# A change to a kernel

A Trainium2 kernel in raw Bass. Each change is traced through the code before it is run; then its result is given, and at the end why.

## The inputs

From the reference program:

~~~python
kernel_name = 'mk_vit_tower_d1_tok_img1024_r4_8afc2c'
~~~

The reference program's inputs, by name, type and shape:

~~~text
x: float32 [64, 3, 96, 96]
L0_tok_ln1_w: float32 [768]
L0_tok_ln1_b: float32 [768]
L0_tok_lin_w: float32 [768, 256]
L0_tok_lin_b: float32 [256]
L0_tok_ln2_w: float32 [256]
L0_tok_ln2_b: float32 [256]
L0_tok_pos_embedding: float32 [1, 37, 256]
L0_tok_cls_token: float32 [1, 1, 256]
L0_attn_Wq: float32 [256, 256]
L0_attn_bq: float32 [256]
L0_attn_Wk: float32 [256, 256]
L0_attn_bk: float32 [256]
L0_attn_Wv: float32 [256, 256]
L0_attn_bv: float32 [256]
L0_attn_Wo: float32 [256, 256]
L0_attn_bo: float32 [256]
L0_ffn_Wg: float32 [256, 1024]
L0_ffn_bg: float32 [1024]
L0_ffn_Wu: float32 [256, 1024]
L0_ffn_bu: float32 [1024]
L0_ffn_Wd: float32 [1024, 256]
L0_ffn_bd: float32 [256]
L0_ffn_Wq: float32 [256, 512]
L0_ffn_keys: float32 [4, 64, 2, 64]
L0_ffn_down_embed: float32 [1024, 256]
L0_ffn_up_embed: float32 [1024, 256]
~~~

## The kernel

This version passes the check below. Parts that the changes do not touch are left out, as marked.

~~~python
from contextlib import ExitStack
import concourse.bass as bass
from concourse import mybir
F32 = mybir.dt.float32
F32R = mybir.dt.float32r
BF16 = mybir.dt.bfloat16
ALU = mybir.AluOpType
ACT = mybir.ActivationFunctionType
AX = mybir.AxisListType.X
B, CH, IMG, P = 64, 3, 96, 16
NP_ = (IMG // P) ** 2
S = NP_ + 1
PD = P * P * CH
D = 256
H, DK = 16, 16
G = 3
R = G * S
C = R + 1
NA = -(-B // G)
KP = PD // 128
KG = 2
KD = D // 128
HC = H // KD
HB = H // 4
QR = 32
# ... lines 26 to 32 left out
PW = 2 * 128
PH, NK, RET = 4, 64, 64
# ... lines 35 to 39 left out
def late(t, n):
    return not isinstance(t, int) or t >= n
def steps(engine, body, n, ahead, behind):
    first = -ahead
# ... lines 44 to 53 left out
def tile_at(j, u, k):
    q = u + k
    return 2 * j + q, j + q // 2, q % 2
def vit_tower(nc, I, out, h1_dram):
    with ExitStack() as ctx:
        def sb(name, shape, dt=F32):
            return ctx.enter_context(nc.sbuf_tensor(name, shape, dt))
        def sem(name):
# ... lines 62 to 69 stand in the diff
        eps = sb("eps", [128, 1])
        mhalf = sb("mhalf", [128, 1])
# ... lines 72 to 76 left out
        simw_hi = sb("simw_hi", [128, KD, 2 * PH * NK], F32R)
        simw_lo = sb("simw_lo", [128, KD, 2 * PH * NK], F32R)
        h1 = sb("h1", [C, 2, D])
        w_lin = sem("w_lin")
        w_a = sem("w_a")
        w_sim = sem("w_sim")
        w_b = sem("w_b")
        w_b2 = sem("w_b2")
        w_b3 = sem("w_b3")
        const_f = sem("const_f")
# ... lines 87 to 105 stand in the diff
        wide_lo = sem("wide_lo")
        simw_ps = sem("simw_ps")
# ... lines 108 to 120 left out
        grid = sb("grid", [128, PH, T8, T8])
        best = sb("best", [128, PH, T8])
        rel = sb("rel", [128, PH, T8])
        neg_m = sb("neg_m", [128, PH])
        neg_lse = sb("neg_lse", [128, PH])
        with ExitStack() as cp:
            def sp_(name, shape, dt=F32):
# ... lines 128 to 139 stand in the diff
        wu_lo = sb("wu_lo", [128, KD, F], F32R)
        wg_hi = sb("wg_hi", [128, KD, F], F32R)
# ... lines 142 to 144 left out
        ps_x = ps("ps_x", [128, 512])
        ps_yl = ps("ps_yl", [128, 2, 512])
        ps_y = ps_yl[:, 0, :]
        ps_l = ps_yl[:, 1, :]
        ps_o = ps("ps_o", [128, 512])
        ps_s = ps("ps_s", [128, 4, 512])
        ps_m, ps_e, ps_out = ps_x, ps_yl, ps_o
# ... lines 152 to 163 left out
        def by_feature(pe, ps, w_hi, w_lo, c):
            p, half = c // 2, c % 2
            w = width(p)
            for i in range(HM):
                m = half * HM + i
                cols = slice(m * 128, (m + 1) * 128)
                dst = ps[:, i // 2, (i % 2) * PW:(i % 2) * PW + w]
# ... lines 171 to 201 left out
        def similarities(pe, t):
            p, cols = t // 2, slice(t % 2 * 128, t % 2 * 128 + 128)
# ... lines 204 to 215 left out
        def round_hfT(act, p):
# ... lines 217 to 221 left out
            act.activation(hfT_hi[:, p % 2, :, 0:w], by_k(ps_m, w), ACT.Copy).then_inc(q["hi_ready"], 1)
        def split_hfT(dve, p):
            w = width(p)
            dve.wait_ge(q["hi_ready"], p + 1)
            dve.tensor_tensor(hfT_lo[:, p % 2, :, 0:w], by_k(ps_m, w), hfT_hi[:, p % 2, :, 0:w],
                              ALU.subtract).then_inc(q["lo_ready"], 1)
        def copy_sims(act, t):
            act.wait_ge(q["sim_ps"], t + 1)
            if t >= 2:
                act.wait_ge(q["pair_ready"], PH * (t - 1))
            act.activation(sims[:, t % 2, :, :, :].rearrange("p a b c -> p (a b c)"), ps_m[:, :],
                           ACT.Copy).then_inc(q["sims_ready"], 1)
# ... lines 234 to 243 left out
        def scale_shift_f(pool, t):
# ... lines 245 to 250 left out
            pool.tensor_tensor(neg_mean[:, :], mvf[:, v, 0:1], minus_one[:, :], ALU.mult).then_inc(q["negmean_ready"], 1)
            pool.tensor_tensor(vef[:, :], mvf[:, v, 1:2], eps[:, :], ALU.add).then_inc(q["vef_ready"], 1)
# ... lines 253 to 256 left out
            pool.tensor_tensor(shift[:, v:v + 1], neg_mean[:, :], rstdf[:, v:v + 1],
                               ALU.mult).then_inc(q["shift_ready"], 1)
# ... lines 259 to 270 left out
        def top_pairs(dve, t):
            dve.wait_ge(q["top_ready"], t + 1)
            dve.tensor_tensor(grid[:, :, :, :],
                              top[:, 0, :, :].unsqueeze(3).to_broadcast([128, PH, T8, T8]),
                              top[:, 1, :, :].unsqueeze(2).to_broadcast([128, PH, T8, T8]),
                              ALU.add).then_inc(q["grid_ready"], 1)
# ... lines 277 to 281 left out
        def relative(dve, t):
            dve.wait_ge(q["best_ready"], t + 1)
            dve.tensor_scalar(neg_m[:, :], best[:, :, 0], -1.0, None, ALU.mult).then_inc(q["negm_ready"], 1)
            dve.tensor_tensor(rel[:, :, :], best[:, :, :],
                              best[:, :, 0:1].to_broadcast([128, PH, T8]),
                              ALU.subtract).then_inc(q["rel_ready"], 1)
        with ExitStack() as ca:
            def sa(name, shape, dt=F32):
                return ca.enter_context(nc.sbuf_tensor(name, shape, dt))
# ... lines 291 to 296 stand in the diff
            wq = sa("wq", [128, KD, D])
            wk = sa("wk", [128, KD, D])
            wv = sa("wv", [128, KD, D])
            wo = sa("wo", [128, KD, D])
            bv = sa("bv", [C, D])
            bo = sa("bo", [C, D])
            mask_b = sa("mask_b", [128, 2 * C + 2 * HB * C], BF16)
            simw = sa("simw", [128, KD, 2 * PH * NK])
# ... lines 305 to 315 left out
            mv1 = sa("mv1", [C, 2, 2])
# ... lines 317 to 319 left out
            rstd = sa("rstd", [C, 3, 2])
# ... lines 321 to 344 left out
            mv2_ready = sem("mv2_ready")
            st3_ready = sem("st3_ready")
# ... lines 347 to 352 stand in the diff
            xT_ready = sem("xT_ready")
            lin_ps = sem("lin_ps")
            y_ready = sem("y_ready")
# ... lines 356 to 368 left out
            mask_zero = sem("mask_zero")
# ... lines 370 to 377 left out
            rden_ready = sem("rden_ready")
            oT_ready = sem("oT_ready")
# ... lines 380 to 409 stand in the diff
            def _(sp):
                def load_x(t, j, u):
                    if late(t, 2):
                        sp.wait_ge(st1_ready, t - 1)
                    sp.dma_start(xin[:, u, :], I["x"][t, :, :]).then_inc(x_loaded[u], 16)
                def load_xT(t, j, u):
                    if late(t, 2):
                        sp.wait_ge(xT_ready, t - 1)
                    sp.dma_start(xT[:, u, :, :], I["xT"][t, :, :, :]).then_inc(xT_loaded[u], 16)
                def store(t, j, u):
                    sp.wait_ge(h1_ready, t + 1)
                    if isinstance(t, int) and t == NA - 1:
                        new = B - (NA - 1) * G
                        sp.dma_start(h1_dram[(B - new) * S:B * S, :],
                                     h1[R - new * S:R, u, :]).then_inc(h1_stored[u], 16)
                    else:
                        sp.dma_start(h1_dram[bass.ds(t * R, R), :], h1[0:R, u, :]).then_inc(h1_stored[u], 16)
                def body(j, u, has):
# ... lines 428 to 432 left out
                    if has(3) and not has(4):
                        for v in (0, 1):
                            sp.wait_ge(h1_stored[v], 16 * (3 - v))
                        for v in range(4):
                            sp.dma_start(hx[:, v, :], h1_dram[v * 128:(v + 1) * 128, :]).then_inc(h_loaded[v], 16)
# ... lines 438 to 455 stand in the diff
                for r in range(H // HB):
                    sp.dma_start(diag[C:C + 4, r * HB:(r + 1) * HB, :],
                                 mask_b[0:4, 2 * C + HB * C:2 * C + 2 * HB * C]
                                 .rearrange("p (a b) -> p a b", a=HB)).then_inc(mask_moved, 16)
                sp.wait_ge(const_c, 1)
                sp.dma_start(sum_lhs[C:C + 4, :], mask_b[0:4, C:2 * C]).then_inc(mask_moved, 16)
                load_x(3, 1, 1)
                load_xT(3, 1, 1)
                for dst, src in loads_b:
                    sp.dma_start(dst, src).then_inc(w_b2, 16)
                steps(sp, body, NA, 4, 1)
# ... lines 467 to 476 stand in the diff
                pool.memset(minus_one[:, :], -1.0).then_inc(const_f, 1)
                pool.wait_ge(const_f, 3)
                def make_rstd(k, t, var, dst, done):
                    if late(t, 1):
                        pool.wait_ge(done, t)
                    pool.tensor_tensor(ve[:, k, :], var, eps[0:C, :], ALU.add).then_inc(ve_ready[k], 1)
                    pool.wait_ge(ve_ready[k], t + 1)
                    pool.tensor_tensor(dst, ve[:, k, :], mhalf[0:C, :], ALU.pow).then_inc(done, 1)
                def rstd_x(t, j, u):
                    pool.wait_ge(mv1_ready, t + 1)
# ... lines 487 to 492 stand in the diff
                        pool.wait_ge(h_ready, t - 1)
                    make_rstd(1, t, mv2[:, u, 1:2], rstd[:, 1, u:u + 1], rstd2_ready)
                def scale_shift_h(t, j, u):
                    pool.wait_ge(mv3_ready, t + 1)
                    if late(t, 1):
                        pool.wait_ge(hn_ready, t)
                        pool.wait_ge(shift3_ready, t)
                    pool.tensor_tensor(neg_mu3[:, :], mv3[:, u, 0:1], minus_one[0:C, :],
                                       ALU.mult).then_inc(negmu3_ready, 1)
# ... lines 502 to 504 left out
                    pool.tensor_tensor(shift3[:, u:u + 1], neg_mu3[:, :], rstd[:, 2, u:u + 1],
                                       ALU.mult).then_inc(shift3_ready, 1)
                def residual_base(t, j, u):
                    if not late(t, 1):
                        pool.wait_ge(w_a, n_loads_a)
# ... lines 510 to 512 left out
                    pool.tensor_tensor(hb[:, u, :], h[:, u, :], bo[:, :], ALU.add).then_inc(hb_ready, 1)
                def diagonals(t, b):
                    heads = slice(b * HB, (b + 1) * HB)
                    pool.wait_ge(max_ready, 4 * t + b + 1)
                    pool.tensor_tensor(diag[0:C, heads, :],
                                       nident[:, :].unsqueeze(1).to_broadcast([C, HB, C]),
                                       mx[:, heads].unsqueeze(2).to_broadcast([C, HB, C]),
                                       ALU.mult).then_inc(diag_ready, 1)
# ... lines 521 to 540 left out
            def _(dve):
# ... lines 542 to 545 left out
                    dve.memset(ones_eo[:, e, e * DK:(e + 1) * DK], 1.0).then_inc(heads_ready, 1)
                def fold_gain():
# ... lines 548 to 564 stand in the diff
                    dve.tensor_tensor(bq_even_odd[:, :, :], bq[:, :].unsqueeze(2).to_broadcast([128, KD, 2]),
                                      parity[:, :].unsqueeze(1).to_broadcast([128, KD, 2]),
# ... lines 567 to 575 stand in the diff
                    dve.tensor_tensor(pos_add[:, :], pos_add[:, :], pos[:, :], ALU.add).then_inc(pos_ready, 1)
# ... lines 577 to 581 left out
                def normaliser(t, j, u):
                    dve.wait_ge(pv_ps, t + 1)
                    dve.reciprocal(rden[:, :, :],
                                   ps_o[:, KD * C:2 * KD * C].rearrange("p (k c) -> p k c", k=KD)).then_inc(rden_ready, 1)
                def normalise(t, j, u):
                    dve.wait_ge(rden_ready, t + 1)
                    dve.tensor_tensor(oT[:, :, :], ps_o[:, 0:KD * C].rearrange("p (k c) -> p k c", k=KD),
                                      rden[:, :, :], ALU.mult).then_inc(oT_ready, 1)
# ... lines 590 to 597 left out
                def residual(t, j, u):
                    dve.wait_ge(wo_ps, t + 1)
                    dve.wait_ge(hb_ready, t + 1)
                    if late(t, 2):
# ... lines 602 to 604 left out
                    dve.tensor_tensor(h1[:, u, :], ps_o[0:C, 0:D], hb[:, u, :], ALU.add).then_inc(h1_ready, 1)
                def stats1(t, j, u):
                    dve.wait_ge(x_loaded[u], 16 * (j + 1))
# ... lines 608 to 619 stand in the diff
                    dve.wait_ge(xT_hi_ready, t + 1)
                    if late(t, 1):
                        dve.wait_ge(lin_ps, t)
                    if not isinstance(t, int):
                        dve.wait_ge(st3_ready, t)
                    dve.tensor_tensor(xT_lo[:, :, :], xT[:, u, :, :], xT_hi[:, :, :],
                                      ALU.subtract).then_inc(xT_ready, 1)
                def weigh(t, j, u):
# ... lines 628 to 630 left out
                    dve.scalar_tensor_tensor(yw[:, :], y[:, :], mv2[:, u, 0:1], ln2_w[:, :],
                                             ALU.subtract, ALU.mult).then_inc(yw_ready, 1)
                def tokens(t, j, u):
# ... lines 634 to 638 left out
                    dve.scalar_tensor_tensor(h[:, u, :], yw[:, :], rstd[:, 1, u:u + 1], pos_add[:, :],
                                             ALU.mult, ALU.add).then_inc(h_ready, 1)
                    dve.wait_ge(h_ready, t + 1)
                    dve.bn_stats(st3[:, u, :], h[:, u, :]).then_inc(st3_ready, 1)
                def values(t, j, u):
                    dve.wait_ge(v_ps, t + 1)
                    dve.tensor_tensor(v_eo[:, u, :, :].rearrange("p h (e d) -> p h e d", e=2)[:, :, :, 0:DK],
                                      ps_l[0:C, 0:D].rearrange("p (h e d) -> p h e d", e=2, d=DK),
                                      bv[:, :].rearrange("p (h e d) -> p h e d", e=2, d=DK),
                                      ALU.add).then_inc(v_ready, 1)
                def low_simw():
                    dve.wait_ge(simw_hi_ready, 1)
                    dve.tensor_tensor(simw_lo[:, :, :], simw[:, :, :], simw_hi[:, :, :],
                                      ALU.subtract).then_inc(simw_ready, 1)
                def low_wide(n, lo, w, hi):
                    dve.wait_ge(wide_hi, n + 1)
                    dve.tensor_tensor(lo[:, :, :], w[:, :, :], hi[:, :, :], ALU.subtract).then_inc(wide_lo, 1)
                def body(j, u, has):
# ... lines 657 to 669 stand in the diff
                        split_hfT(dve, 0)
                    if has(-1):
                        normaliser(*tile_at(j, u, -1))
                        normalise(*tile_at(j, u, -1))
# ... lines 674 to 681 stand in the diff
                        values(*tile_at(j, u, 1))
# ... lines 683 to 704 left out
            def _(act):
                def norm3(t, j, u):
                    act.wait_ge(shift3_ready, t + 1)
                    act.activation(hn[:, :], h[:, u, :], ACT.Identity, bias=shift3[:, u:u + 1],
                                   scale=rstd[:, 2, u:u + 1]).then_inc(hn_ready, 1)
                def round_xT(t, j, u):
                    act.wait_ge(xT_loaded[u], 16 * (j + 1))
                    if late(t, 1):
                        act.wait_ge(lin_ps, t)
# ... lines 714 to 729 stand in the diff
                                   ACT.Copy).then_inc(hnT_ready, 1)
                def copy_k(t, j, u):
                    if not late(t, 1):
                        act.wait_ge(w_a, n_loads_a)
# ... lines 734 to 746 left out
                def copy_q(t, j, u):
                    act.wait_ge(q_ps, t + 1)
                    for c in range(KD):
                        for e in range(2):
                            i = act.activation(q_eo[:, c, e, :], ps_y[:, c * C:(c + 1) * C], ACT.Identity,
                                               bias=bq_even_odd[:, c, e:e + 1], scale=parity[:, e:e + 1])
                    i.then_inc(q_ready, 1)
                def body(j, u, has):
                    if has(1):
                        norm3(*tile_at(j, u, 1))
                    if has(3):
# ... lines 758 to 763 stand in the diff
                        copy_k(*tile_at(j, u, 1))
# ... lines 765 to 776 left out
                    if has(1) and not has(2):
# ... lines 778 to 814 stand in the diff
                    if late(t, 1):
                        pe.wait_ge(p_ready, t)
                    for c in range(KD):
                        for e in range(2):
                            for r in range(NQ):
                                s = 2 * c + e
                                pe.matmul(ps_s[0:C, r, s * C:(s + 1) * C], q_eo[r * QR:(r + 1) * QR, c, e, :],
# ... lines 822 to 831 left out
                def scores(t, j, u):
                    for c in range(KD):
                        for r in range(NQ):
                            if c == 0:
                                pe.wait_ge(max_ready, 4 * t + r + 1)
                            pe.matmul(ps_s[0:C, r, 2 * c * C:2 * (c + 1) * C], kT[r * QR:(r + 1) * QR, c, :],
                                      q_eo[r * QR:(r + 1) * QR, c, :, :], start=c == 0, stop=False)
                def transpose_hn(t, j, u):
                    pe.wait_ge(hn_ready, t + 1)
                    if late(t, 1):
                        pe.wait_ge(q_ready, t)
                    for k in range(KD):
# ... lines 844 to 849 stand in the diff
                                  start=False, stop=True).then_inc(st_ps, 1)
                def project_v(t, j, u, late_y):
                    pe.wait_ge(hnT_ready, t + 1)
                    if not late(t, 1):
                        pe.wait_ge(w_a, n_loads_a)
                    pe.wait_ge(y_ready, late_y)
# ... lines 856 to 864 left out
                def project_q(t, j, u):
                    for m in range(KD):
                        for k in range(KD):
                            i = pe.matmul(ps_y[:, m * C:(m + 1) * C], wq[:, k, m * 128:(m + 1) * 128], hnT[:, k, :],
                                          start=k == 0, stop=k == KD - 1)
                    i.then_inc(q_ps, 1)
# ... lines 871 to 879 stand in the diff
                    if late(t, 2):
                        pe.wait_ge(v_ready, t - 1)
                    elif late(t, 1):
                        pe.wait_ge(y_ready, t)
# ... lines 884 to 889 stand in the diff
                    i.then_inc(lin_ps, 1)
                def weighted_values(t, j, u):
                    pe.wait_ge(p_ready, t + 1)
                    pe.wait_ge(v_ready, t + 1)
                    if late(t, 1):
# ... lines 895 to 902 left out
                    for c in range(KD):
                        for e in range(2):
                            for r in range(NQ):
                                n = r * HB + 2 * c + e
                                i = pe.matmul(ps_o[r * QR:(r + 1) * QR, (KD + c) * C:(KD + c + 1) * C],
# ... lines 908 to 910 left out
                def body(j, u, has):
# ... lines 912 to 919 stand in the diff
                    if last:
# ... lines 921 to 951 left out
        with ExitStack() as cb:
# ... lines 953 to 978 left out
            def _(sp):
                def load_h(t):
                    sp.wait_ge(q["hf_ready"], t - 3)
                    sp.dma_start(hx[:, t % 4, :], h1_dram[rows_at(t):rows_at(t) + 128, :]).then_inc(h_loaded[t % 4], 16)
                def load_residual(t):
                    if t >= 2:
                        sp.wait_ge(stored[t % 2], 16 * (t // 2))
                    sp.dma_start(hr[:, t % 2, :],
                                 h1_dram[rows_at(t):rows_at(t) + 128, :]).then_inc(hr_loaded[t % 2], 16)
                def store(t):
                    sp.wait_ge(q["res_ready"], t + 1)
# ... lines 990 to 992 left out
                sp.dma_start(bd[:, :], I["bd"].to_broadcast([128, D])).then_inc(w_b3, 16)
                sp.dma_start(up[:, :, :], I["up"]).then_inc(w_b3, 16)
                for u in (0, 1):
                    sp.wait_ge(h1_stored[u], 16 * ((NA + 1 - u) // 2))
# ... lines 997 to 1003 left out
                for u in (0, 1):
                    sp.wait_ge(stored[u], 16 * ((NB + 1 - u) // 2))
            @block.gpsimd
            def _(pool):
                pool.memset(heads_one[:, :], float(PH)).then_inc(q["const_ready"], 1)
                pool.wait_ge(w_b3, 32)
                def add_heads(t, half, done):
                    n = 2 * half + 1
                    if half == 0:
                        pool.wait_ge(q["picked_ready"], PH * t + n + 1)
# ... lines 1014 to 1029 left out
            def _(dve):
# ... lines 1031 to 1037 left out
                def split_hid(c):
                    p, half = c // 2, c % 2
# ... lines 1040 to 1060 left out
                def pick(t, n):
                    dve.wait_ge(q["epair_ready"], PH * t + n + 1)
                    dst = pair[:, n, :, :].rearrange("p a b -> p (a b)")
                    if n % 2 == 0:
                        if t:
                            dve.wait_ge(q["coefT_ps"], t)
                        dst = coef[:, n // 2, :]
# ... lines 1068 to 1086 left out
                def weights(t):
                    p, cols = t // 2, slice(t % 2 * 128, t % 2 * 128 + 128)
# ... lines 1089 to 1139 left out
            def _(act):
# ... lines 1141 to 1150 left out
                def expert_silu(c):
                    p, half = c // 2, c % 2
# ... lines 1153 to 1171 left out
                def round_hid(c):
                    p, half = c // 2, c % 2
# ... lines 1174 to 1182 left out
                def shares(t, n):
                    act.wait_ge(q["lse_ready"], t + 1)
                    act.wait_ge(q["pair_ready"], PH * t + n + 1)
# ... lines 1186 to 1218 left out
            def _(pe):
                def mlp_out(t):
                    p, cols = t // 2, slice(t % 2 * 128, t % 2 * 128 + 128)
# ... lines 1222 to 1229 left out
                def transpose_coef(t):
                    if t + 2 < 2 * NP:
                        pe.wait_ge(q["gate_ready"], t + 3)
                    for half in range(2):
                        if t == NB - 1:
                            pe.wait_ge(q["last_ready"], half + 1)
                        else:
                            pe.wait_ge(q["high_done" if half else "low_done"], 16 * (t + 1))
# ... lines 1238 to 1268 left out
def kernel(**inputs):
    import numpy as np
    import concourse.bacc as bacc
    from concourse.bass_utils import run_bass_kernel_spmd
    a = {k.replace("L0_", ""): np.asarray(v) for k, v in inputs.items()}
    def rows(w):
# ... lines 1275 to 1280 stand in the diff
    for t in range(NA):
        for g in range(G):
            x[t, g * S + 1:(g + 1) * S] = patches[min(G * t, B - G) + g]
    xT = x.reshape(NA, C, KP, 128).transpose(0, 3, 2, 1)
    image = np.zeros((G, C), np.float32)
    for g in range(G):
# ... lines 1287 to 1291 left out
    mask = np.concatenate([
        np.concatenate([ones, image_q]), np.concatenate([ones, image]),
        np.tile(np.concatenate([far, near_k]), (1, HB)), np.tile(np.concatenate([far, near_q]), (1, HB)),
    ], axis=1)
    feeds = {
        "x": x, "xT": xT,
        "ident": np.eye(128, dtype=np.float32),
# ... lines 1299 to 1316 stand in the diff
    nc = bacc.Bacc("TRN2", target_bir_lowering=False, num_devices=1)
    args = {k[3:]: nc.dram_tensor(k, v.shape, F32, kind="ExternalInput").ap() for k, v in feeds.items()}
# ... lines 1319 to 1323 left out
~~~

## The check

Each version is built for the chip and then run in the instruction-level simulator with its race detector on. The run must end, and the outputs must be finite and agree with the reference within bounds. A version can fail by a data race, a semaphore race, a deadlock, NaN or inf, wrong values, a read of memory that it has not written, or a refusal by the build. The simulator fills memory that was never written with NaN and refuses most reads of bytes that still belong to an earlier tile. The race detector takes semaphore waits and drains, with what follows from them, as order. Queue order serves between TensorE's matmuls and transposes, except in the row-tile case below; on another engine it does not order a compute instruction's write after an earlier compute instruction's read, whatever the distance. It also counts as data races, when nothing orders them, two engines on one PSUM bank and 32-partition quadrant, reads included; two matmuls from different row tiles of one tiling mode into one bank and quadrant; and two Pool instructions in which different Q7 cores both read or both write the same 16 partitions, the cores being counted from each operand's start partition. A wait on an engine's compute instruction covers its earlier compute instructions. Most reads of SBUF or PSUM bytes last written under another tensor's name are refused, padding included.

## Change 1, to the kernel above

~~~diff
--- before.py
+++ after.py
@@ -62,8 +62,6 @@
             return ctx.enter_context(nc.semaphore(name))
         ident = sb("ident", [128, 128])
         parity = sb("parity", [128, 2])
-        ln1_w = sb("ln1_w", [128, KP])
-        ln1_b = sb("ln1_b", [128, KP])
         bq = sb("bq", [128, KD])
         bq_even_odd = sb("bq_even_odd", [128, KD, 2])
         bk = sb("bk", [128, KD])
@@ -87,19 +85,18 @@
         const_c = sem("const_c")
         mask_ready = sem("mask_ready")
         mask_moved = sem("mask_moved")
-        rep_ready = sem("rep_ready")
+        rows_ps = sem("rows_ps")
+        rows_ready = sem("rows_ready")
+        spread_ps = sem("spread_ps")
+        w_bias = sem("w_bias")
         bias_ready = sem("bias_ready")
         heads_ready = sem("heads_ready")
         fold_ready = sem("fold_ready")
-        share_ready = sem("share_ready")
-        col_mean_ps = sem("col_mean_ps")
-        centred = sem("centred")
+        ones_ready = sem("ones_ready")
         lin_hi_ready = sem("lin_hi_ready")
         lin_lo_ready = sem("lin_lo_ready")
         simw_hi_ready = sem("simw_hi_ready")
-        bias_ps = sem("bias_ps")
         pos_ready = sem("pos_ready")
-        pos_zero = sem("pos_zero")
         h1_stored = [sem("h1_stored0"), sem("h1_stored1")]
         h_loaded = [sem("h_loaded0"), sem("h_loaded1"), sem("h_loaded2"), sem("h_loaded3")]
         wide_hi = sem("wide_hi")
@@ -128,12 +125,12 @@
                 return cp.enter_context(nc.sbuf_tensor(name, shape, dt))
             lin_w = sp_("lin_w", [128, KP, D])
             lin_f = sp_("lin_f", [128, KP, D])
-            lin_c = sp_("lin_c", [128, KP, D])
             mask_f = sp_("mask_f", [128, 2 * C + 2 * HB * C])
-            wqf = sp_("wqf", [RET, 2 * PH, D])
-            keys = sp_("keys", [RET, 2 * PH, NK])
-            ln1_b_rep = sp_("ln1_b_rep", [128, KP, C])
-            share = sp_("share", [128, 128])
+            wqf = sp_("wqf", [2 * RET, PH, D])
+            keys = sp_("keys", [2 * RET, PH, NK])
+            ln1_wb = sp_("ln1_wb", [128, KP, QR + 1])
+            rows_sb = sp_("rows_sb", [QR + 1, D])
+            ones_f = sp_("ones_f", [QR + 1, C])
         down_hi = sb("down_hi", [128, KD, NE], F32R)
         down_lo = sb("down_lo", [128, KD, NE], F32R)
         wu_hi = sb("wu_hi", [128, KD, F], F32R)
@@ -291,6 +288,9 @@
             lin_hi = sa("lin_hi", [128, KP, D], F32R)
             lin_lo = sa("lin_lo", [128, KP, D], F32R)
             lin_bias = sa("lin_bias", [C, D])
+            colsum = sa("colsum", [C, D])
+            off = sa("off", [C, D])
+            mr = sa("mr", [C, 2])
             ln2_w = sa("ln2_w", [C, D])
             pos = sa("pos", [C, D])
             pos_add = sa("pos_add", [C, D])
@@ -347,6 +347,9 @@
             mv3_ready = sem("mv3_ready")
             ve_ready = [ctx.enter_context(nc.semaphore(f"ve_ready{k}")) for k in range(3)]
             rstd1_ready = sem("rstd1_ready")
+            mr_ready = sem("mr_ready")
+            off_ready = sem("off_ready")
+            colsum_ready = sem("colsum_ready")
             rstd2_ready = sem("rstd2_ready")
             rstd3_ready = sem("rstd3_ready")
             xT_hi_ready = sem("xT_hi_ready")
@@ -380,30 +383,22 @@
             wo_ps = sem("wo_ps")
             h1_ready = sem("h1_ready")
             block = ca.enter_context(nc.Block())
-            loads_lin = [
-                (ident[:, :], I["ident"]), (ln1_w[:, :], I["ln1_w"]), (ln1_b[:, :], I["ln1_b"]),
+            loads_a = [
+                (parity[:, :], I["parity"]), (bk[:, :], I["bk"]), (bq[:, :], I["bq"]), (ident[:, :], I["ident"]),
             ]
-            loads_a = [(lin_bias[:, :], I["lin_b"].to_broadcast([C, D])), (parity[:, :], I["parity"])]
             loads_a2 = [
                 (wv[:, :, :], I["wv"]), (wk[:, :, :], I["wk"]), (wq[:, :, :], I["wq"]),
-                (bk[:, :], I["bk"]), (bq[:, :], I["bq"]), (bv[:, :], I["bv"].to_broadcast([C, D])),
+                (bv[:, :], I["bv"].to_broadcast([C, D])),
                 (nident[:, :], I["nident"]), (bo[:, :], I["bo"].to_broadcast([C, D])), (wo[:, :, :], I["wo"]),
             ]
             loads_mask = [(mask_f[r * QR:r * QR + 4, :], I["mask"]) for r in range(NQ)]
-            loads_rows = []
-            for g in range(G):
-                loads_rows += [
-                    (ln2_w[g * S + 1:(g + 1) * S, :], I["ln2_w"].to_broadcast([NP_, D])),
-                    (pos_add[g * S + 1:(g + 1) * S, :], I["ln2_b"].to_broadcast([NP_, D])),
-                    (pos_add[g * S:g * S + 1, :], I["cls"]),
-                    (pos[g * S:(g + 1) * S, :], I["pos"]),
-                ]
+            loads_rows = [(ln2_w[:, :], I["ln2_w"]), (pos_add[:, :], I["ln2_b_cls"]), (pos[:, :], I["pos"])]
             loads_b = [
                 (down[:, :, :], I["down"]),
                 (wg[:, :, :], I["wg"]), (wu[:, :, :], I["wu"]), (bg[:, :], I["bg"]), (bu[:, :], I["bu"]),
                 (wd[:, :, :], I["wd"]),
             ]
-            n_loads_lin = 16 * (len(loads_lin) + 1)
+            n_loads_lin = 16 * 2
             n_loads_a = 16 * (len(loads_a) + len(loads_a2) + len(loads_mask))
             n_loads_rows = 16 * len(loads_rows)
             @block.sync
@@ -438,18 +433,14 @@
                 load_xT(0, 0, 0)
                 sp.dma_start(lin_w[:, :, :], I["lin_w"]).then_inc(w_lin, 16)
                 load_x(0, 0, 0)
-                load_xT(1, 0, 1)
-                load_x(1, 0, 1)
                 for dst, src in ((wqf[:, :, :], I["wqf"]), (keys[:, :, :], I["keys"])):
                     sp.dma_start(dst, src).then_inc(w_sim, 16)
+                load_xT(1, 0, 1)
+                for dst, src in loads_rows:
+                    sp.dma_start(dst, src).then_inc(w_b, 16)
+                load_x(1, 0, 1)
                 for dst, src in loads_a2:
                     sp.dma_start(dst, src).then_inc(w_a, 16)
-                sp.wait_ge(mask_zero, 1)
-                for dst, src in loads_mask:
-                    sp.dma_start(dst, src).then_inc(w_a, 16)
-                sp.wait_ge(pos_zero, 3)
-                for dst, src in loads_rows:
-                    sp.dma_start(dst, src).then_inc(w_b, 16)
                 load_x(2, 1, 0)
                 load_xT(2, 1, 0)
                 sp.wait_ge(mask_ready, 1)
@@ -467,10 +458,7 @@
             @block.gpsimd
             def _(pool):
                 pool.memset(mask_f[:, :], 0.0).then_inc(mask_zero, 1)
-                pool.memset(share[:, :], 1.0 / PD).then_inc(share_ready, 1)
-                pool.memset(ln2_w[:, :], 0.0).then_inc(pos_zero, 1)
-                pool.memset(pos_add[:, :], 0.0).then_inc(pos_zero, 1)
-                pool.memset(pos[:, :], 0.0).then_inc(pos_zero, 1)
+                pool.memset(ones_f[:, :], 1.0).then_inc(ones_ready, 1)
                 pool.memset(sum_lhs[:, :], 1.0).then_inc(const_c, 1)
                 pool.memset(eps[:, :], EPS).then_inc(const_f, 1)
                 pool.memset(mhalf[:, :], -0.5).then_inc(const_f, 1)
@@ -487,6 +475,9 @@
                     if late(t, 2):
                         pool.wait_ge(y_ready, t - 1)
                     make_rstd(0, t, mv1[:, u, 1:2], rstd[:, 0, u:u + 1], rstd1_ready)
+                    pool.wait_ge(rstd1_ready, t + 1)
+                    pool.tensor_tensor(mr[:, u:u + 1], mv1[:, u, 0:1], rstd[:, 0, u:u + 1],
+                                       ALU.mult).then_inc(mr_ready, 1)
                 def rstd_y(t, j, u):
                     pool.wait_ge(mv2_ready, t + 1)
                     if late(t, 2):
@@ -548,17 +539,12 @@
                     dve.wait_ge(w_lin, n_loads_lin)
                     for k in range(0, KP, KG):
                         dve.tensor_tensor(lin_f[:, k:k + KG, :], lin_w[:, k:k + KG, :],
-                                          ln1_w[:, k:k + KG].unsqueeze(2).to_broadcast([128, KG, D]),
+                                          ln1_wb[:, k:k + KG, 0:1].to_broadcast([128, KG, D]),
                                           ALU.mult).then_inc(fold_ready, 1)
-                def centre():
-                    dve.wait_ge(col_mean_ps, 1)
-                    for k in range(0, KP, KG):
-                        dve.tensor_tensor(lin_c[:, k:k + KG, :], lin_f[:, k:k + KG, :],
-                                          ps_m[:, 0:D].unsqueeze(1).to_broadcast([128, KG, D]),
-                                          ALU.subtract).then_inc(centred, 1)
+                def low_linear():
                     for k in range(0, KP, KG):
                         dve.wait_ge(lin_hi_ready, k // KG + 1)
-                        dve.tensor_tensor(lin_lo[:, k:k + KG, :], lin_c[:, k:k + KG, :], lin_hi[:, k:k + KG, :],
+                        dve.tensor_tensor(lin_lo[:, k:k + KG, :], lin_f[:, k:k + KG, :], lin_hi[:, k:k + KG, :],
                                           ALU.subtract).then_inc(lin_lo_ready, 1)
                 def bf16_masks():
                     dve.wait_ge(w_a, n_loads_a)
@@ -567,9 +553,11 @@
                                       ALU.mult).then_inc(bqe_ready, 1)
                     dve.tensor_copy(mask_b[:, :], mask_f[:, :]).then_inc(mask_ready, 1)
                 def fold_bias():
-                    bf16_masks()
-                    dve.wait_ge(bias_ps, 1)
-                    dve.tensor_tensor(lin_bias[:, :], ps_o[0:C, 0:D], lin_bias[:, :], ALU.add).then_inc(bias_ready, 1)
+                    dve.wait_ge(spread_ps, 1)
+                    dve.tensor_copy(colsum[:, :], ps_m[0:C, 0:D]).then_inc(colsum_ready, 1)
+                    dve.wait_ge(w_bias, 16)
+                    dve.tensor_tensor(lin_bias[:, :], ps_y[0:C, 0:D], lin_bias[:, :], ALU.add).then_inc(bias_ready, 1)
+                    dve.wait_ge(colsum_ready, 1)
                     dve.wait_ge(bias_ready, 1)
                 def positions():
                     dve.wait_ge(w_b, n_loads_rows)
@@ -608,12 +596,16 @@
                     dve.bn_stats(st1[:, u, 0:6], xin[:, u, 0:PD // 2])
                     dve.bn_stats(st1[:, u, 6:12], xin[:, u, PD // 2:PD]).then_inc(st1_ready, 1)
                 def embed(t, j, u):
-                    if not late(t, 1):
-                        fold_bias()
+                    dve.wait_ge(mr_ready, t + 1)
+                    if late(t, 1):
+                        dve.wait_ge(y_ready, t)
+                    dve.scalar_tensor_tensor(off[:, :], colsum[:, :], mr[:, u:u + 1], lin_bias[:, :],
+                                             ALU.mult, ALU.subtract).then_inc(off_ready, 1)
                     dve.wait_ge(lin_ps, t + 1)
                     dve.wait_ge(rstd1_ready, t + 1)
-                    dve.scalar_tensor_tensor(y[:, :], ps_l[0:C, 0:D], rstd[:, 0, u:u + 1], lin_bias[:, :],
-                                             ALU.mult, ALU.add).then_inc(y_ready, 1)
+                    dve.wait_ge(off_ready, t + 1)
+                    dve.scalar_tensor_tensor(y[:, :], ps_l[0:C, 0:D], rstd[:, 0, u:u + 1], off[:, :],
+                                             ALU.mult, ALU.subtract).then_inc(y_ready, 1)
                     dve.wait_ge(y_ready, t + 1)
                     dve.bn_stats(st2[:, u, :], y[:, :]).then_inc(st2_ready, 1)
                 def split_xT(t, j, u):
@@ -657,13 +649,13 @@
                     t2, u2 = tile_at(j, u, 2)[::2]
                     t3, u3 = tile_at(j, u, 3)[::2]
                     if has(2):
-                        if not late(t2, 1):
-                            centre()
                         embed(*tile_at(j, u, 2))
                     if has(0):
                         row_max(*tile_at(j, u, 0), 0, 1)
                     if has(2):
                         aggregate(st2_ready, mv2, st2, mv2_ready, t2, u2)
+                    if has(2) and not has(1):
+                        split_xT(*tile_at(j, u, 3))
                     if has(0):
                         row_max(*tile_at(j, u, 0), 1, 4)
                     if has(0) and not has(1):
@@ -674,8 +666,13 @@
                     if has(2):
                         weigh(*tile_at(j, u, 2))
                         tokens(*tile_at(j, u, 2))
-                    if has(3):
+                    if has(2) and not has(1):
+                        bf16_masks()
+                    if has(3) and (has(1) or not has(2)):
                         split_xT(*tile_at(j, u, 3))
+                    if has(3) and not has(2):
+                        low_linear()
+                        fold_bias()
                     if has(2):
                         aggregate(st3_ready, mv3, st3, mv3_ready, t2, u2)
                     if has(1):
@@ -714,16 +711,21 @@
                     act.activation(xT_hi[:, :, :], xT[:, u, :, :], ACT.Copy).then_inc(xT_hi_ready, 1)
                 def round_weights():
                     for k in range(0, KP, KG):
-                        act.wait_ge(centred, k // KG + 1)
-                        act.activation(lin_hi[:, k:k + KG, :], lin_c[:, k:k + KG, :],
+                        act.wait_ge(fold_ready, k // KG + 1)
+                        act.activation(lin_hi[:, k:k + KG, :], lin_f[:, k:k + KG, :],
                                        ACT.Copy).then_inc(lin_hi_ready, 1)
+                def copy_rows():
+                    act.wait_ge(rows_ps, 1)
+                    act.activation(rows_sb[:, :], ps_o[0:QR + 1, 0:D], ACT.Copy).then_inc(rows_ready, 1)
                 def round_wide(hi, w):
                     act.wait_ge(w_b2, 16 * len(loads_b))
                     act.activation(hi[:, :, :], w[:, :, :], ACT.Copy).then_inc(wide_hi, 1)
                 def round_simw():
                     act.wait_ge(simw_ps, 1)
-                    act.activation(simw[:, :, :], ps_s[:, 0:KD, :], ACT.Copy)
-                    act.activation(simw_hi[:, :, :], ps_s[:, 0:KD, :], ACT.Copy).then_inc(simw_hi_ready, 1)
+                    src = ps_s[:, :, 0:PH * NK].rearrange("p (e k) c -> p k e c", e=2)
+                    act.activation(simw[:, :, :].rearrange("p k (e c) -> p k e c", e=2), src, ACT.Copy)
+                    act.activation(simw_hi[:, :, :].rearrange("p k (e c) -> p k e c", e=2), src,
+                                   ACT.Copy).then_inc(simw_hi_ready, 1)
                 def copy_hnT(t, j, u):
                     act.wait_ge(hnT_ps, t + 1)
                     act.activation(hnT[:, :, :], ps_y[:, 0:KD * C].rearrange("p (k c) -> p k c", k=KD),
@@ -758,6 +760,8 @@
                         round_xT(*tile_at(j, u, 3))
                         if not late(tile_at(j, u, 3)[0], 1):
                             round_weights()
+                            copy_rows()
+                        if has(2) and not has(1):
                             round_simw()
                     if has(1):
                         copy_hnT(*tile_at(j, u, 1))
@@ -778,37 +782,32 @@
                         round_wide(wg_hi, wg)
                         norm_f(act, 0)
                         norm_f(act, 1)
-                for dst, src in loads_lin:
-                    act.dma_start(dst, src).then_inc(w_lin, 16)
+                act.dma_start(ln1_wb[:, :, :], I["ln1_wb"]).then_inc(w_lin, 16)
+                act.dma_start(lin_bias[:, :], I["lin_b"].to_broadcast([C, D])).then_inc(w_bias, 16)
                 for dst, src in loads_a:
                     act.dma_start(dst, src).then_inc(w_a, 16)
-                act.wait_ge(w_lin, n_loads_lin)
-                act.activation(ln1_b_rep[:, :, :], ln1_b[:, :].unsqueeze(2).to_broadcast([128, KP, C]),
-                               ACT.Copy).then_inc(rep_ready, 1)
+                act.wait_ge(mask_zero, 1)
+                for dst, src in loads_mask:
+                    act.dma_start(dst, src).then_inc(w_a, 16)
                 steps(act, body, NA, 3, 1)
                 copy_sims(act, 0)
             @block.tensor
             def _(pe):
-                def bias_product():
-                    pe.wait_ge(rep_ready, 1)
+                def row_products():
+                    pe.wait_ge(w_lin, n_loads_lin)
                     for k in range(KP):
-                        i = pe.matmul(ps_o[0:C, 0:D], ln1_b_rep[:, k, :], lin_w[:, k, :],
+                        i = pe.matmul(ps_o[0:QR + 1, 0:D], ln1_wb[:, k, :], lin_w[:, k, :],
                                       start=k == 0, stop=k == KP - 1)
-                    i.then_inc(bias_ps, 1)
-                def column_means():
-                    pe.wait_ge(share_ready, 1)
-                    for k in range(KP):
-                        if k % KG == 0:
-                            pe.wait_ge(fold_ready, k // KG + 1)
-                        i = pe.matmul(ps_m[:, 0:D], share[:, :], lin_f[:, k, :], start=k == 0, stop=k == KP - 1)
-                    i.then_inc(col_mean_ps, 1)
-                def prepare(t, j, u):
-                    column_means()
-                    bias_product()
-                    fold_similarities()
+                    i.then_inc(rows_ps, 1)
+                def spread_rows():
+                    pe.wait_ge(rows_ready, 1)
+                    pe.wait_ge(ones_ready, 1)
+                    pe.matmul(ps_m[0:C, 0:D], ones_f[0:1, :], rows_sb[0:1, :], start=True, stop=True)
+                    pe.matmul(ps_y[0:C, 0:D], ones_f[QR:QR + 1, :], rows_sb[QR:QR + 1, :],
+                              start=True, stop=True).then_inc(spread_ps, 1)
                 def scores_for_max(t, j, u):
                     if not late(t, 1):
-                        pe.wait_ge(mask_moved, 16 * (H // HB + 1))
+                        pe.wait_ge(mask_ready, 1)
                         pe.wait_ge(simw_hi_ready, 1)
                     pe.wait_ge(k_ready, t + 1)
                     pe.wait_ge(q_ready, t + 1)
@@ -844,6 +843,8 @@
                         i = pe.transpose(ps_y[:, k * C:(k + 1) * C], hn[:, k * 128:(k + 1) * 128], ident[0:C, 0:C])
                     i.then_inc(hnT_ps, 1)
                 def shift(t, j, u):
+                    if not late(t, 1):
+                        pe.wait_ge(mask_moved, 16 * (H // HB + 1))
                     for b in range(4):
                         pe.wait_ge(diag_ready, 4 * t + b + 1)
                         pe.matmul(ps_s[0:C, b, 0:HB * C], sum_lhs[:, :], diag[:, b * HB:(b + 1) * HB, :],
@@ -871,9 +872,12 @@
                 def fold_similarities():
                     pe.wait_ge(w_sim, 32)
                     for k in range(KD):
-                        for n in range(2 * PH):
-                            i = pe.matmul(ps_s[:, k, n * NK:(n + 1) * NK], wqf[:, n, k * 128:(k + 1) * 128],
-                                          keys[:, n, :], start=True, stop=True)
+                        for n in range(PH):
+                            for e in range(2):
+                                half = slice(e * RET, (e + 1) * RET)
+                                i = pe.matmul(ps_s[:, KD * e + k, n * NK:(n + 1) * NK],
+                                              wqf[half, n, k * 128:(k + 1) * 128], keys[half, n, :],
+                                              start=True, stop=True)
                     i.then_inc(simw_ps, 1)
                 def linear(t, j, u):
                     pe.wait_ge(xT_ready, t + 1)
@@ -884,6 +888,8 @@
                     for k in range(KP):
                         if not late(t, 1) and k % KG == 0:
                             pe.wait_ge(lin_lo_ready, k // KG + 1)
+                        if not late(t, 1) and k == KG:
+                            spread_rows()
                         pe.matmul(ps_l[0:C, 0:D], xT_hi[:, k, :], lin_lo[:, k, :], start=k == 0, stop=False)
                         pe.matmul(ps_l[0:C, 0:D], xT_hi[:, k, :], lin_hi[:, k, :], start=False, stop=False)
                         i = pe.matmul(ps_l[0:C, 0:D], xT_lo[:, k, :], lin_hi[:, k, :], start=False, stop=k == KP - 1)
@@ -912,8 +918,10 @@
                     t2 = tile_at(j, u, 2)[0]
                     if has(2):
                         if not late(t2, 1):
-                            prepare(*tile_at(j, u, 2))
+                            row_products()
                         linear(*tile_at(j, u, 2))
+                        if not late(t2, 1):
+                            fold_similarities()
                     last = has(0) and not has(1)
                     if has(0):
                         scores_for_max(*tile_at(j, u, 0))
@@ -1275,6 +1283,18 @@
         return np.ascontiguousarray(w.reshape(-1, 128, w.shape[1]).transpose(1, 0, 2))
     def cols(b):
         return np.ascontiguousarray(b.reshape(-1, 128).T)
+    def image_rows(w):
+        r = np.zeros((C, D), np.float32)
+        for g in range(G):
+            r[g * S:(g + 1) * S] = w
+        return r
+    def token_rows(first, other):
+        return image_rows(np.concatenate([first[None], np.tile(other, (NP_, 1))]))
+    def halves(w):
+        return np.ascontiguousarray(w.reshape(RET, 2, PH, -1).transpose(1, 0, 2, 3).reshape(2 * RET, PH, -1))
+    ln1_wb = np.zeros((128, KP, QR + 1), np.float32)
+    ln1_wb[:, :, 0] = cols(a["tok_ln1_w"])
+    ln1_wb[:, :, QR] = cols(a["tok_ln1_b"])
     n = IMG // P
     patches = a["x"].reshape(B, CH, n, P, n, P).transpose(0, 2, 4, 3, 5, 1).reshape(B, NP_, PD)
     x = np.zeros((NA, C, PD), np.float32)
@@ -1299,18 +1319,19 @@
         "nident": -np.eye(C, dtype=np.float32),
         "parity": np.tile(np.kron(np.eye(2, dtype=np.float32), np.ones((DK, 1), np.float32)), (NQ, 1)),
         "mask": mask,
-        "ln1_w": cols(a["tok_ln1_w"]), "ln1_b": cols(a["tok_ln1_b"]),
+        "ln1_wb": ln1_wb,
         "lin_w": rows(a["tok_lin_w"]), "lin_b": a["tok_lin_b"][None],
-        "ln2_w": a["tok_ln2_w"][None], "ln2_b": a["tok_ln2_b"][None],
-        "cls": a["tok_cls_token"][0], "pos": a["tok_pos_embedding"][0],
+        "ln2_w": token_rows(np.zeros(D, np.float32), a["tok_ln2_w"]),
+        "ln2_b_cls": token_rows(a["tok_cls_token"][0, 0], a["tok_ln2_b"]),
+        "pos": image_rows(a["tok_pos_embedding"][0]),
         "wq": rows(a["attn_Wq"].T), "wk": rows(a["attn_Wk"].T), "wv": rows(a["attn_Wv"].T),
         "wo": rows(a["attn_Wo"].T),
         "bq": cols(a["attn_bq"]), "bk": cols(a["attn_bk"]),
         "bv": a["attn_bv"][None], "bo": a["attn_bo"][None],
         "wg": rows(a["ffn_Wg"]), "wu": rows(a["ffn_Wu"]), "wd": rows(a["ffn_Wd"]),
         "bg": cols(a["ffn_bg"]), "bu": cols(a["ffn_bu"]), "bd": a["ffn_bd"][None],
-        "wqf": np.ascontiguousarray(a["ffn_Wq"].reshape(D, 2 * PH, RET).transpose(2, 1, 0)),
-        "keys": np.ascontiguousarray(a["ffn_keys"].transpose(3, 2, 0, 1).reshape(RET, 2 * PH, NK)),
+        "wqf": halves(a["ffn_Wq"].reshape(D, 2 * PH, RET).transpose(2, 1, 0)),
+        "keys": halves(a["ffn_keys"].transpose(3, 2, 0, 1).reshape(RET, 2 * PH, NK)),
         "down": rows(a["ffn_down_embed"].T), "up": rows(a["ffn_up_embed"]),
     }
     feeds = {f"in_{k}": np.ascontiguousarray(v) for k, v in feeds.items()}
~~~

### Trace

1. Hunks in order:
 - `ln1_w`, `ln1_b` go; semaphores are swapped (net +2 overall).
 - Temporary pool `cp`: `lin_c`, `ln1_b_rep`, `share` go; `wqf`, `keys` fold onto 128 partitions; `ln1_wb`, `rows_sb`, `ones_f` are new.
 - `ca` gains `colsum`, `off`, `mr`.
 - Loads are regrouped (`ident` joins `w_a`; `lin_bias` gets `w_bias`; masks go to the Act queue; token rows arrive whole).
 - Pool writes `ones_f` and `mr`.
 - DVE: `centre` is replaced by `low_linear`, `fold_bias` is rewritten, `embed` uses `off`, and `bf16_masks` and `split_xT` move.
 - Act: `copy_rows`, and `round_simw` with a new source.
 - PE: `row_products`, `spread_rows`, later `fold_similarities`, and changed mask waits.
 - Host arrays follow.

2. Space. `cp` was 6144·3+4480+8192+2048+2688+512 = 36352 B per partition and is now 6144·2+4480+4096+1024+792+1024+448 = 24152 B. `ca` grows by 2056 B and the fixed part loses 48 B. NE and F are left out, so the total cannot be formed; growth is about 2 KB.

3. Buffers allocated after `cp` closes reuse its bytes. Could `down_hi` or a sibling overwrite `wqf`, whose reader now runs later? `round_wide` waits for all of `w_b2`. SP issues those DMAs only after `mask_ready` and `xT_ready` 2, hence after `lin_ps` 1. That covers `lin_w`, `lin_f`, `ln1_wb`, `rows_sb`, `ones_f` and `mask_f`. `fold_similarities` comes after `lin_ps`, but the wide writes need `w_b2`; on Act they follow `round_simw`, which waits `simw_ps`. DVE low parts follow `wide_hi`. The region only shrinks, so no new buffer overlaps it.

4. Start-up, by hand. `w_lin` receives 16 from `lin_w` and 16 from `ln1_wb`: 32 = `n_loads_lin`. PE `row_products` writes `ps_o[0:33]` and raises `rows_ps`. Act runs `round_xT(0)`, then `round_weights` on `fold_ready` 1..3, then `copy_rows`. DVE in its first step with `has(3)` runs `split_xT(0)`, `low_linear`, then `fold_bias`, which waits `spread_ps`. PE enters `linear(0)`; k=0,1 need `lin_lo_ready` 1; k=2 needs 2, then `spread_rows` needs `rows_ready`. Nothing there needs the DVE past `low_linear`, so there is no cycle. The call of `fold_gain` is in left-out lines.

5. Does `spread_rows` break a bank? Its K=1 matmuls use row tiles 0 and 32, but go to `ps_m` and `ps_y`, different banks. The open group is in `ps_l`, the other bank of `ps_yl`, so `start=True` clears no bits of it. DVE reads `ps_m` and `ps_y` in `fold_bias`; the next PE write of `ps_y` is `transpose_hn(0)`, after `hn_ready`, which descends from later DVE work. `ps_o` is read by Act before `rows_ready`. Operands start at partitions 0 and 32, legal. `rows_sb` and `ones_f` are written over all 33 partitions and waited for.

6. `ident` moved to `w_a`, but `transpose_hn(0)` waits only `hn_ready`. Is it a race? `hn_ready` 1 needs `shift3_ready`, then Pool `scale_shift_h` on `mv3_ready` 1. DVE produces that in `aggregate(st3_ready, ...)`, which in the step `has(2) and not has(1)` follows `bf16_masks()`, with `dve.wait_ge(w_a, n_loads_a)`. The chain carries the wait. Closed. `n_loads_a` = 16·(4+7+4) = 240, all issued without needing DVE work.

7. `embed`. `off = colsum·mr − lin_bias`, `y = ps·rstd − off = rstd·(xW − mean·colsum) + bias`: algebra right. Row 0 of the product is the column sum of gained weights; row 32 is ln1_b·W. `fold_bias` waits `colsum_ready` and `bias_ready`, so both are visible to DVE. `off` is overwritten after `y_ready` t, its last reader, and read after `off_ready` t+1. For t=2, `mr[:,0]` was read by embed(0); Pool waits `y_ready` 1, after it.

8. `mv1` has a new late Pool reader. Could DVE's aggregate for t+2 overwrite it? `embed(t)` waits `mr_ready` t+1 and opens the DVE body, before any aggregate at offset 3 or 4 for t+2. Closed. Pool reads `rstd` after `rstd1_ready` t+1, all operands starting at partition 0.

9. `split_xT`. The step with tile 0 at offset 2 takes it early; the other condition excludes exactly that step, and `has(2) and not has(1)` cannot recur at the tail. So it runs once per tile. Tile 1 needs `xT_hi_ready` 2 and `lin_ps` 1; Act's `round_xT(1)` needs `lin_ps` 1. No cycle.

10. `fold_similarities`. Halves e=0 (rows 0–63) write banks 0,1 and e=1 (rows 64–127) banks 2,3, so row tiles never share a bank. The Act source `(e k) c -> p k e c` takes bank 2e+k, columns 0..255, all written; destination column e·256+n·64 matches the old n order, and `halves` splits 2·PH e-major. `scores_for_max(0)` waits `simw_hi_ready`, whose instruction also covers the first copy.

11. Masks. `scores_for_max` now waits `mask_ready` alone, while `mask_moved` 80 moves to `shift`, the printed reader of `diag` rows 112–115 and `sum_lhs`. Lines 822–831, the mask matmul, are left out; four replicated mask strips at 32r suit reads of `mask_b`. SP waits `mask_ready`, given by DVE after `w_a`, whose DMAs are already issued.

12. Rows. `ln2_w`, `pos_add`, `pos` arrive as full [112, 256] arrays with row 111 zero and class rows 0 / cls; three loads give `w_b` 48. The zeroing waits go with the memsets they guarded. `lin_bias` waits `w_bias` 16.

13. Weighing: no fault found. The riskiest new access is PE's read of `ident` in `transpose_hn(0)`, closed by `dve.wait_ge(w_a, n_loads_a)` in the moved `bf16_masks()`. Remaining doubt is in left-out call sites and space. The forecast is a pass.

Verdict before the run: it passes the check (chance of passing: 79 in 100).

### Result

The version passed the check. It also gave the right result on a Trainium2 chip.

## Why change 1 passed

A near version failed with a data race:

~~~text
PsumBankConflict: PSUM bank conflict (core 0): PE WRITE(ps_x) and the earlier PE WRITE(ps_x) both use PSUM bank 0, partitions 0-31, and nothing orders them: the earlier instruction is PE instruction #13 and engine PE is only synchronized with PE instructions through #6. PSUM collision: two Tensor Engine matmuls from different row tiles (stationary operands at SBUF partitions 0 and 32, tiling mode 32x128) write the same PSUM bank quadrant (partitions 0-111 and 0-111) without ordering. The PE array runs different row tiles of one tiling mode concurrently; on trn2 this is NRT error 1004 (PSUM_COLLISION) at 4 or more fp32 columns per matmul and silently wrong sums at 1-2 columns.
[cut]
~~~

From that version to this one (the hunks that bear on the fault; 3 others are left out):

~~~diff
--- before.py
+++ after.py
@@ -557,5 +557,5 @@
                     dve.tensor_copy(colsum[:, :], ps_m[0:C, 0:D]).then_inc(colsum_ready, 1)
                     dve.wait_ge(w_bias, 16)
-                    dve.tensor_tensor(lin_bias[:, :], ps_m[0:C, D:2 * D], lin_bias[:, :], ALU.add).then_inc(bias_ready, 1)
+                    dve.tensor_tensor(lin_bias[:, :], ps_y[0:C, 0:D], lin_bias[:, :], ALU.add).then_inc(bias_ready, 1)
                     dve.wait_ge(colsum_ready, 1)
                     dve.wait_ge(bias_ready, 1)
@@ -802,5 +804,5 @@
                     pe.wait_ge(ones_ready, 1)
                     pe.matmul(ps_m[0:C, 0:D], ones_f[0:1, :], rows_sb[0:1, :], start=True, stop=True)
-                    pe.matmul(ps_m[0:C, D:2 * D], ones_f[QR:QR + 1, :], rows_sb[QR:QR + 1, :],
+                    pe.matmul(ps_y[0:C, 0:D], ones_f[QR:QR + 1, :], rows_sb[QR:QR + 1, :],
                               start=True, stop=True).then_inc(spread_ps, 1)
                 def scores_for_max(t, j, u):
~~~

The easiest place to break was `spread_rows`. Its two one-row matmuls take their stationary operands from `ones_f[0:1, :]` and `ones_f[QR:QR + 1, :]`, which start at partitions 0 and 32, so they sit in different row tiles. Nothing between them makes PE wait.

The line that keeps it right is the second output, `ps_y[0:C, 0:D]`. The first goes to `ps_m`, which is `ps_x`, and `ps_y` is half of `ps_yl`, a different bank.

The near version wrote `ps_m[0:C, D:2 * D]` instead. The message matches those lines: two PE writes of `ps_x`, stationary partitions 0 and 32, tiling mode 32x128, output partitions 0-111 in both. Disjoint columns did not help. Synchronization through #6 fits `rows_ready` covering only the six matmuls of `row_products`.

The deciding rule is in the PSUM page and the message alike: matmuls from different row tiles of one tiling mode may not write one bank and quadrant unordered. Queue order is not enough there. The consumer moved too: `fold_bias` reads `ps_y[0:C, 0:D]` after `spread_ps`. The open group in `linear` uses `ps_l`, another bank, so `start=True` clears none of its bits.

The trace in hindsight. The forecast was right. Step 5 decided it: it named row tiles 0 and 32 and found `ps_m` and `ps_y` in different banks. Step 13 ranked the `ident` read as riskiest instead, yet the near version broke at the place step 5 closed. The counts hold on recount: 36352 and 24152 bytes, `n_loads_a` 240 with four masks, `mask_moved` 80, `w_b` 48. Step 4 rested on the left-out call of `fold_gain`, step 11 on the left-out mask matmul, and step 2 could form no space total. The build and simulator pass settle those doubts for the checker, and the separate chip run gave the right result.

To carry over. When a change adds small matmuls of one tiling mode whose stationary operands start at different 32-partition row groups, check that their outputs lie in different PSUM banks or quadrants, or are ordered by a wait or an explicit drain; disjoint columns of one bank and quadrant do not separate them.
